# A change to a kernel

A Trainium2 kernel in raw Bass. Each change is traced through the code before it is run; then its result is given, and at the end why.

## The inputs

The reference program's inputs, by name, type and shape:

~~~text
L0_attn_x: float32 [1, 2048, 128]
L0_attn_Wq: float32 [16, 128]
L0_attn_bq: float32 [16]
L0_attn_Wk: float32 [16, 128]
L0_attn_bk: float32 [16]
L0_attn_Wv: float32 [128, 128]
L0_attn_bv: float32 [128]
L0_attn_gamma: float32 [1]
L0_ffn_gate_w: float32 [128, 64]
L0_ffn_gate_bias: float32 [64]
L0_ffn_all_gate_proj: float32 [64, 128, 96]
L0_ffn_all_up_proj: float32 [64, 128, 96]
L0_ffn_all_down_proj: float32 [64, 96, 128]
L0_ffn_sh_gate: float32 [128, 192]
L0_ffn_sh_up: float32 [128, 192]
L0_ffn_sh_down: float32 [192, 128]
L1_attn_W_off: float32 [128, 64]
L1_attn_b_off: float32 [64]
L1_attn_W_attn: float32 [128, 32]
L1_attn_b_attn: float32 [32]
L1_attn_W_out: float32 [128, 128]
L1_attn_b_out: float32 [128]
L1_ffn_gate_w: float32 [8, 128]
L1_ffn_gate_up_proj: float32 [8, 1024, 128]
L1_ffn_down_proj: float32 [8, 128, 512]
~~~

## The kernel

This version passes the check below. Parts that the changes do not touch are left out, as marked.

~~~python
import math
from contextlib import ExitStack
import concourse.bass as bass
import numpy as np
from concourse import mybir
P = 128
T = 2048
NT = T // P
BANK = 512
CH = 512
NC = T // CH
H = 8
DQK, DV = 2, 16
G = 2
HG = H // G
KROWS = 9 * DQK
KSC = KROWS + 3
EPS = 1e-5
E0, TOP0, SCALE0 = 64, 6, 2.5
E1, TOP1 = 8, 2
HP, PT = 32, 4
H0, SH = 96, 192
TILES0 = (T * TOP0 + E0 * (P - 1)) // P
PAIRS0 = (TILES0 + 1) // 2
BLOCKS0 = E0 * T // P
NXP = 6
NYP = 4
I1 = 512
ROUND = 1.5 * 2.0 ** 23
XW = P + 1 + E1
# ... lines 31 to 36 stand in the diff
PF_COLS = [("vx", P), ("vy", P), ("rows", 2 * P)]
PB_COLS = [("ud", 2 * P), ("selq", 2 * P), ("selk", 4 * P)]
def columns(cols):
    at, out = 0, {}
    for name, n in cols:
        out[name] = (at, at + n)
        at += n
    return out, at
FC, NF = columns(F32_COLS)
BC, NB = columns(BF_COLS)
PFC, NPF = columns(PF_COLS)
PBC, NPB = columns(PB_COLS)
DIRS = 32
PARTS = 3 * 2 * H * DQK
HIGH_PARTS, MIDDLE_PARTS = (1, 2, 4, 6), (3, 5, 7, 8)
def constants():
    c = {}
    p = np.arange(P)
    c["ident"] = c["identb"] = np.eye(P)
# ... lines 56 to 89 left out
    selw, sela, selb = np.zeros((P, 2, P)), np.zeros((P, 2, P)), np.zeros((P, 4, P))
    for m in range(2):
        selw[64 + 16 * m + p // 8, m, p] = 1
# ... lines 93 to 95 left out
    c["selw"], c["sela"], c["selb"] = selw.reshape(P, -1), sela.reshape(P, -1), selb.reshape(P, -1)
# ... lines 97 to 108 left out
def build(nc, a, out):
# ... lines 110 to 118 left out
    with ctx:
        def sb(name, shape, dt=f32, stack=ctx):
            return stack.enter_context(nc.sbuf_tensor(name, shape, dt))
        sems = {}
        def sem(name):
            if name not in sems:
                sems[name] = ctx.enter_context(nc.semaphore(name))
            return sems[name]
        CF = sb("CF", [P, NF])
        CB = sb("CB", [P, NB], bf16)
        X = sb("X", [P, NT, P])
# ... lines 130 to 157 left out
        slot0 = sb("slot0", [P, NT, TOP0], i32)
        slotc = sb("slotc", [P, NT, TOP0], i32)
        og = sb("og", [P, 16])
        wtok = sb("wtok", [P, NT, TOP0])
        PS = ctx.enter_context(nc.psum_tensor("PS", [P, 8 * BANK], f32))
        def cf(name, lo=0, hi=None):
            s, e = FC[name]
            return CF[:, s + lo:(s + hi if hi else e)]
# ... lines 166 to 174 left out
        def bank(b, n=1):
            return PS[:, b * BANK:(b + n) * BANK]
# ... lines 177 to 225 left out
        GB = sb("GB", [P, NT, TOP0, P], f32, home)
        home.close()
        low = ExitStack()
        sb("unused1", [P, 27488], f32, low)
        W1D = sb("W1D", [P, E1, I1 // P, P], f32, low)
        W1GU = sb("W1GU", [P, E1, 2 * I1], f32, low)
        low.close()
        lk = ExitStack()
        sb("unused2", [P, E0 * 2 * H0], f32, lk)
        OL = sb("OL", [P, 4, 2 * HP], f32, lk)
        TS = sb("TS", [P, NT, 3 * HP], f32, lk)
        ix = [sb(f"ix{i}", [P, 4, HP], f32, lk) for i in range(4)]
        lmax = sb("lmax", [P, 4, 8], f32, lk)
        TI = sb("TI", [2 * HP, T], bf16, lk)
        TW = sb("TW", [3 * HP, T], f32, lk)
        OH = [sb(f"OH{i}", [P, CH], f32, lk) for i in range(4)]
        WE = [sb(f"WE{i}", [P, CH], f32, lk) for i in range(2)]
        AW = [sb(f"AW{i}", [P, CH], f32, lk) for i in range(2)]
        PR = [sb(f"PR{i}", [P, CH], f32, lk) for i in range(2)]
# ... lines 245 to 251 stand in the diff
        key1 = sb("key1", [P, 4, E1], f32, lk)
        mask1 = sb("mask1", [P, 4, E1], f32, lk)
        MB = sb("MB", [P, NT, E1], bf16, lk)
        top1 = sb("top1", [P, 4, 8], f32, lk)
        rmax1 = sb("rmax1", [P, 4], f32, lk)
        root_off = sb("root_off", [P, 4], f32, lk)
        passed = sb("passed", [P, E1, NT], f32, lk)
        prod = sb("prod", [P, E1, E1], f32, lk)
        ntile = sb("ntile", [P, E1], f32, lk)
        upto = sb("upto", [P, E1], f32, lk)
        over = sb("over", [P, TILES1, 1 + E1], f32, lk)
        onehot = sb("onehot", [P, TILES1, E1], f32, lk)
        below1 = sb("below1", [1, TILES1, E1], f32, lk)
        tilef = sb("tilef", [1, 3, TILES1], f32, lk)
        tiles1 = sb("tiles1", [1, 2, TILES1], i32, lk)
        slot = sb("slot", [P, NT, TOP1], i32, lk)
        lk.close()
# ... lines 269 to 284 left out
        IN_FLIGHT = 3
# ... lines 286 to 301 left out
            c, g, half = ROUNDS[rnd]
            return rnd, c, g, half, n, hp
        def place_of(u):
            return u - ROUND_START[UNITS[u][0]]
        ACT_RELUS = (14, 25, 27, 31)
        LATE_RELUS = (18, 21, 25)
        def routing_place(u):
            rnd, c, g, half, n, hp = pair_of(u)
            if c >= 1 and half is None and g == 0:
                return place_of(u)
            return u - ROUND_START[HALVES] if half == 0 else -1
        def late_place(u):
            return u - ROUND_START[HALVES + 2] if pair_of(u)[3] == 1 else -1
        def sums_at(rnd):
            c, g, half = ROUNDS[rnd]
            return (6 + rnd % 2) * BANK if half is None else 6 * BANK + g * HALF
        def relu_on_act(u):
# ... lines 319 to 324 stand in the diff
            at = (2 * row + side) * P + i
            return nc.values_load_multi_w_load_instructions(
                table[0:1, at:at + n], engines=(engine,), min_val=0, max_val=top,
                skip_runtime_bounds_check_because="DVE bounds every number of the table to the blocks and experts there are")[1]
        @block.sync
        def _(sp):
            def load(dst, src, name="loaded"):
                sp.dma_start(dst, src).then_inc(sem(name), 16)
            def rows_in(q):
                load(X[:, 4 * q:4 * q + 4, :], a["x"][q * CH:(q + 1) * CH, :].rearrange("(t p) c -> p t c", p=P), f"rows_in{q}")
            rows_in(0)
            rows_in(2)
            load(CF[:, 0:P], a["consts"][:, 0:P], "qkv_loaded")
            load(wqk[:, :], a["wqk"], "qkv_loaded")
            load(bqk[:, :], a["bqk"], "qkv_loaded")
            load(wvt[:, :], a["wvt"], "qkv_loaded")
            load(bvb[:, :], a["bv"].partition_broadcast(P), "qkv_loaded")
# ... lines 342 to 396 left out
            sp.wait_ge(sem("scattered0"), 16 * NT * TOP0)
# ... lines 398 to 430 left out
        def _(pe):
            mm = nc.tensor.matmul
            ident = cf("ident")
            def turned(q):
                pe.wait_ge(sem("xn_ready"), q + 1)
                for t in range(4 * q, 4 * q + 4):
                    last = nc.tensor.transpose(PS[:, t * P:(t + 1) * P], XN[:, t, 0:P], ident)
# ... lines 438 to 446 left out
            def extents(c):
# ... lines 448 to 452 left out
                for g in range(G):
                    last = mm(bank(2 * (c % 2) + g), cp("ud", g)[0:PARTS, :], SPL[0:PARTS, c * CH:(c + 1) * CH], start=True, stop=True)
                last.then_inc(sem("extent_psum"), 1)
            def spread(n):
# ... lines 457 to 464 left out
                mm(bank(4 + n % 4), lhs, rhs, start=True, stop=True).then_inc(sem("spread"), 1)
# ... lines 466 to 506 left out
            for c in range(NC):
                mm(bank(4 + c), cb("identb"), QS[1][:, c * CH:(c + 1) * CH], start=True, stop=False, skip_group_check=True)
            pe.wait_ge(sem("bound_ready"), 4)
            for c in range(2, NC):
                mm(bank(c), cb("identb"), QS[0][:, c * CH:(c + 1) * CH], start=True, stop=False, skip_group_check=True)
            pe.wait_ge(sem("single_ready"), MR_READY)
            for g in range(G):
                for t in range(NT):
                    last = mm(PS[:, 4 * g * BANK + t * P:4 * g * BANK + (t + 1) * P], MR[:, g, t, :], cb("identb"),
                              start=(g == 0 and t < NT // 2), stop=True, skip_group_check=True)
                last.then_inc(sem("mrows_psum"), 1)
            def heads_of(u):
                rnd, c, g, half, n, hp = pair_of(u)
                for h in ((hp,) if half is None else range(2)):
                    for k in range(2):
                        r = slice(64 * k, 64 * k + 64)
                        o = bank(2 * (u % 3) + k)
# ... lines 524 to 528 left out
            def scores(u):
# ... lines 530 to 532 left out
                for o, keys, r, x, first in heads_of(u):
                    last = mm(o, keys, QS[g][r, x], start=first, stop=True, skip_group_check=not first)
                last.then_inc(sem("scores_done"), 1)
            def shifted(u):
# ... lines 537 to 541 left out
                for o, keys, r, x, first in heads_of(u):
                    last = mm(o, keys, QM[g][r, x], start=False, stop=True, skip_group_check=True)
                last.then_inc(sem("logits_done"), 1)
            def values(u):
# ... lines 546 to 553 left out
                for j in range(HG):
                    last = mm(PS[32 * j:32 * j + 32, at:at + HALF], VS[:, n, g * HG + j, :],
                              PB[u // 2 % 3][:, 2 * (j % 2) + j // 2, q], start=(n == 0 and hp == 0), stop=(n == NT - 1),
                              skip_group_check=True)
                last.then_inc(sem("values_done"), 1)
            def sums_turned(p, b):
# ... lines 560 to 565 left out
                for tt in range(2):
                    for g in range(G):
                        x = slice((2 * (p % 2) + tt) * P, (2 * (p % 2) + tt + 1) * P)
                        last = nc.tensor.transpose(PS[:, b * BANK + (2 * tt + g) * P:b * BANK + (2 * tt + g + 1) * P],
                                                   OT[g][:, x], ident)
                last.then_inc(sem("o_psum"), 1)
            def rows_turned(s, b):
# ... lines 573 to 575 left out
                for i in range(n):
                    last = nc.tensor.transpose(PS[:, b * BANK + i * P:b * BANK + (i + 1) * P], XN[:, t0 + i, 0:P], ident)
# ... lines 578 to 585 left out
            def counts0(s, b):
# ... lines 587 to 590 left out
                mm(o, cb("before"), chosen[:, t0:t0 + n, :].rearrange("p t e -> p (t e)"), start=True, stop=False,
                   skip_group_check=True)
                for i in range(n - 1):
                    mm(o[:, (i + 1) * E0:].rearrange("p (t e) -> p t e", e=E0), cb("onesb"),
                       chosen[:, t0 + i, :].unsqueeze(1).to_broadcast([P, n - 1 - i, E0]), start=False, stop=False,
                       skip_group_check=True)
                last = mm(o.rearrange("p (t e) -> p t e", e=E0), cb("onesb"), earlier[:, :].unsqueeze(1).to_broadcast([P, n, E0]),
                          start=False, stop=True, skip_group_check=True)
# ... lines 599 to 641 left out
            for t in range(2):
                mm(totals, cb("onesb"), chosen[:, NT - 2 + t, :], start=(t == 0), stop=False, skip_group_check=True)
            mm(totals, cb("onesb"), earlier[:, :], start=False, stop=True, skip_group_check=True).then_inc(sem("single_psum"), 1)
            pe.wait_ge(sem("single_ready"), TABLE_COLS)
            for k in range(2):
                for h in range(2):
                    last = mm(PS[0:1, 2 * BANK + (2 * k + h) * P:2 * BANK + (2 * k + h + 1) * P], tcol[:, k, h:h + 1], ident,
                              start=True, stop=True)
            last.then_inc(sem("table_psum"), 1)
            def pair_turned(i):
# ... lines 652 to 654 left out
                for k in range(2):
                    last = nc.tensor.transpose(PS[:, (i % 2) * BANK + k * P:(i % 2) * BANK + (k + 1) * P], XP[i % NXP][:, k, :], ident)
# ... lines 657 to 689 left out
                    pair_turned(i + 3)
                pair_down(i)
            def shared(q):
                x = slice(q * CH, (q + 1) * CH)
                for i in range(2):
                    u = 2 * q + i
                    if u >= 2:
                        pe.wait_ge(sem("shared_hidden"), u - 1)
                    for k, b, name in ((0, i, "shared_gate"), (1, 2 + i, "shared_up")):
                        mm(bank(b)[0:H0, :], wshg[:, k * SH + i * H0:k * SH + (i + 1) * H0], XT[:, x], start=True,
                           stop=True).then_inc(sem(name), 1)
            def shared_down(q):
                pe.wait_ge(sem("shared_hidden"), 2 * q + 2)
                if q >= 2:
                    pe.wait_ge(sem("shared_added"), q - 1)
                for t in range(4):
                    o = bank(4 + q % 2)[:, t * P:(t + 1) * P]
# ... lines 707 to 715 stand in the diff
            def chunk_turned(n, name, q, b):
                pe.wait_ge(sem(name), q + 1)
                if n >= 2:
                    pe.wait_ge(sem("rows_out"), n - 1)
                for i in range(4):
                    last = nc.tensor.transpose(PS[:, b * BANK + i * P:b * BANK + (i + 1) * P], XN[:, 4 * q + i, 0:P], ident)
                last.then_inc(sem("rows_turned"), 1)
            def offsets(q):
                pe.wait_ge(sem("rows_out"), TURN_OF_LOOKUP[q] + 1)
                if q >= 1:
                    pe.wait_ge(sem("ol_taken"), q)
                    pe.wait_ge(sem("filled_act"), 2 * q)
                for i in range(4):
                    last = mm(PS[:, BANK + i * 64:BANK + (i + 1) * 64], XT[:, (4 * q + i) * P:(4 * q + i + 1) * P], wol[:, :],
                              start=True, stop=True)
                last.then_inc(sem("ol_psum"), 1)
            def router1(q):
# ... lines 733 to 738 left out
            def counts1(q):
# ... lines 740 to 742 left out
                for t in range(4 * q):
                    mm(o, cb("onesb"), MB[:, t, :].unsqueeze(1).to_broadcast([P, 4, E1]), start=(t == 0), stop=False,
                       skip_group_check=True)
                pe.wait_ge(sem("chosen1"), q + 1)
                mm(o, cb("before"), MB[:, 4 * q:4 * q + 4, :], start=(q == 0), stop=False, skip_group_check=True)
                for i in range(3):
                    last = mm(o[:, i + 1:4, :], cb("onesb"), MB[:, 4 * q + i, :].unsqueeze(1).to_broadcast([P, 3 - i, E1]),
                              start=False, stop=(i == 2), skip_group_check=True)
                last.then_inc(sem("counts1_psum"), 1)
                if q == NC - 1:
                    for t in range(NT):
                        last = mm(totals1, cb("onesb"), MB[:, t, :], start=(t == 0), stop=(t == NT - 1), skip_group_check=True)
                    last.then_inc(sem("single_psum"), 1)
            def tables():
                pe.wait_ge(sem("single_ready"), DX_READY)
                mm(PS[:, 7 * BANK:7 * BANK + P], cf("ones"), wout[:, :], start=True, stop=True)
                mm(PS[:, 7 * BANK + P:7 * BANK + P + 8], cf("selx"), dx[:, :], start=True, stop=True).then_inc(sem("single_psum"), 1)
            def weights_turned(q):
                pe.wait_ge(sem("ts_ready"), q + 1)
                if q >= 1:
                    pe.wait_ge(sem("rows_out"), TURN_OF_ROUTER[q - 1] + 1)
                for i in range(4):
                    last = nc.tensor.transpose(PS[0:96, 2 * BANK + i * P:2 * BANK + (i + 1) * P], TS[:, 4 * q + i, :], ident)
                last.then_inc(sem("ts_psum"), 1)
            FILLS = [("b", 0), ("b", 1), ("b", 2), ("w", 0), ("b", 3), ("w", 1), ("a", 0), ("r", 0), ("a", 1), ("r", 1)]
            def fills(q):
                x = slice(q * CH, (q + 1) * CH)
                pe.wait_ge(sem("ti_ready"), 2 * q + 1)
                for kind, i in FILLS:
                    if q == NC - 1 and (kind, i) == ("r", 0):
# ... lines 773 to 781 stand in the diff
                        if i == 3:
                            pe.wait_ge(sem("filled_dve"), 9 * q + 1)
                        last = mm(bank(3 + i % 3), cb("selb")[0:32, i * P:(i + 1) * P], TI[0:32, x], start=True, stop=True)
                    elif kind == "a":
                        pe.wait_ge(sem("filled_dve"), 9 * q + 2 + i)
                        last = mm(bank(4 + i), cb("sela")[32:64, i * P:(i + 1) * P], TI[32:64, x], start=True, stop=True)
# ... lines 788 to 793 stand in the diff
                    last.then_inc(sem("fill_psum"), 1)
            def lookup(q):
                if q >= 1:
                    pe.wait_ge(sem("counts1_out"), q)
                pe.wait_ge(sem("filled_dve"), 9 * q + 9)
                for i in range(4):
                    o = PS[:, 7 * BANK + i:7 * BANK + i + 1]
                    last = mm(o, PR[0][:, i * P:(i + 1) * P], cf("ones", 0, 1), start=True, stop=True, skip_group_check=True)
                last.then_inc(sem("lookup_psum"), 1)
            for q in range(NC - 1):
                if q >= 1:
                    chunk_turned(TURN_OF_ROUTER[q - 1], "xn3_ready", q - 1, 2)
                chunk_turned(TURN_OF_LOOKUP[q], "xn2_ready", q, 0)
# ... lines 807 to 819 stand in the diff
            router1(NC - 2)
            pe.wait_ge(sem("filled_act"), 2 * NC - 2)
            spare_products(8)
            weights_turned(NC - 1)
            fills(NC - 1)
            lookup(NC - 1)
            pe.wait_ge(sem("filled_act"), 2 * NC)
            spare_products(10)
            chunk_turned(TURN_OF_ROUTER[NC - 1], "xn3_ready", NC - 1, 2)
            router1(NC - 1)
            counts1(NC - 1)
            def slots_turned(j):
                pe.wait_ge(sem(f"xg_loaded{j % NXG}"), 16 * (j // NXG + 1))
                if j >= 2:
                    pe.wait_ge(sem("turned_out"), j - 1)
                nc.tensor.transpose(PS[:, (j % 2) * BANK:(j % 2) * BANK + P], XG[j % NXG][:, 0:P], ident).then_inc(sem("turned"), 1)
            def gate_up(j):
                pe.wait_ge(sem("turned_out"), j + 1)
# ... lines 838 to 870 left out
        def _(act):
            A = nc.scalar.activation
# ... lines 873 to 877 left out
            def norm_out(q):
                act.wait_ge(sem("xt_psum"), q + 1)
                nc.scalar.copy(XT[:, q * CH:(q + 1) * CH], bank(q)).then_inc(sem("xt_ready"), 1)
            def high_part(c):
                x = slice(c * CH, (c + 1) * CH)
                act.wait_ge(sem("f_ready"), c + 1)
                nc.scalar.copy(TB[0][:, x], F[:, x]).then_inc(sem("part_ready"), 1)
            def middle_part(c):
                x = slice(c * CH, (c + 1) * CH)
                act.wait_ge(sem("rest1_ready"), c + 1)
                nc.scalar.copy(TB[1][:, x], F[:, x]).then_inc(sem("part_ready"), 1)
            def norm0_act(q):
                act.wait_ge(sem("xn_ready"), q)
                act.wait_ge(sem("norm_terms"), SHIFT_AT[q])
                for t in range(4 * q, 4 * q + 4):
                    last = A(XN[:, t, 0:P], X[:, t, :], ACT.Identity, bias=shift[:, t:t + 1], scale=rstd[:, t:t + 1])
                last.then_inc(sem("xn_ready"), 1)
            def values_out(c):
# ... lines 896 to 898 left out
                nc.scalar.copy(VS[:, 4 * c:4 * c + 4, :, 0:DV], bank(c).rearrange("p (t h d) -> p t h d", h=H, d=DV)).then_inc(
# ... lines 900 to 918 left out
            for n in range(24):
# ... lines 920 to 924 left out
                nc.scalar.copy(o[:, c * CH:(c + 1) * CH], bank(4 + n % 4)).then_inc(sem("copied"), 1)
            act.wait_ge(sem("mrows_psum"), 1)
            nc.scalar.copy(QM[0][:, T // 2:], bank(2, 2)).then_inc(sem("copied"), 1)
            act.wait_ge(sem("mrows_psum"), 2)
            nc.scalar.copy(QM[1][:, 0:T // 2], bank(4, 2)).then_inc(sem("copied"), 1)
            nc.scalar.copy(QM[1][:, T // 2:], bank(6, 2)).then_inc(sem("copied"), 1)
            def sums_out(rnd):
# ... lines 932 to 936 left out
                nc.scalar.copy(OT[g][:, x], PS[:, sums_at(rnd):sums_at(rnd) + x.stop - x.start]).then_inc(sem("sums_taken"), 1)
            def rows_out(s, b):
                t0, n = SUBS[s]
                act.wait_ge(sem("xt_psum"), NC + s + 1)
                nc.scalar.copy(XT[:, t0 * P:(t0 + n) * P], bank(b)[:, 0:n * P]).then_inc(sem("xt_ready"), 1)
            def gates0_out(s, b):
                act.wait_ge(sem("gates0_psum"), s + 1)
                A(sc[:, tiles_of(s), :], PS[:, b * BANK:b * BANK + SUBS[s][1] * E0].rearrange("p (t e) -> p t e", e=E0), ACT.Exp,
                  scale=-1.0).then_inc(sem("gates0_out"), 1)
            for u in range(N_PAIRS):
                rnd, c, g, half, n, hp = pair_of(u)
                r = place_of(u)
                if u + 1 < N_PAIRS and relu_on_act(u + 1):
                    act.wait_ge(sem("scores_done"), u + 2)
                    A(pair_banks(u + 1), pair_banks(u + 1), ACT.Relu, scale=4.0).then_inc(sem("act_relu_done"), 1)
# ... lines 952 to 954 left out
                if half is None:
                    A(PB[u // 2 % 3][:, 2 * hp:2 * hp + 2, :], pair_banks(u).rearrange("p (j q) -> p j q", j=2),
                      ACT.Exp).then_inc(sem("exp_done"), 1)
                else:
                    A(PB[u // 2 % 3][:, :, (u % 2) * HALF:(u % 2 + 1) * HALF].rearrange("p (h k) q -> p k h q", h=2),
# ... lines 960 to 973 left out
            def pair_out(i):
# ... lines 975 to 977 left out
                nc.scalar.copy(YP[i % NYP][:, :, :], PS[:, (6 + i % 2) * BANK:(6 + i % 2) * BANK + 2 * P].rearrange(
# ... lines 979 to 983 left out
                    blocks = numbers(mybir.EngineType.Activation, 1, 1, i, 4, BLOCKS0)
                if i >= NXP:
                    act.wait_ge(sem("pair_turned"), i - NXP + 1)
                act.dma_start(XP[i % NXP][:, 1, :], slots0_dram[ds(blocks[i % 4], 1)].squeeze(0)).then_inc(
                    sem(f"xp_loaded{i % NXP}"), 16)
            act.wait_ge(sem("table_ready"), 1)
            act.wait_ge(sem("scattered0"), 16 * NT * TOP0)
            for i in range(NXP):
                odd_in(i)
            for i in range(PAIRS0):
                act.wait_ge(sem("pair_gates"), i + 1)
                if i >= 2:
                    act.wait_ge(sem("pair_hidden"), i - 1)
                A(SP2[i % 2][:, 0:2 * P], PS[0:H0, (2 + i % 2) * BANK:(2 + i % 2) * BANK + 2 * P], ACT.Silu).then_inc(
                    sem("pair_silu"), 1)
                if i + NXP < PAIRS0:
                    odd_in(i + NXP)
# ... lines 1001 to 1007 stand in the diff
                A(SHS[u % 2], bank(u % 2)[0:H0, :], ACT.Silu).then_inc(sem("shared_silu"), 1)
            def chunk_out(n, q, b):
                act.wait_ge(sem("rows_turned"), n + 1)
                nc.scalar.copy(XT[:, q * CH:(q + 1) * CH], bank(b)).then_inc(sem("rows_out"), 1)
            table_turn = iter(range(1, 12))
            def table_ahead(function):
                A(epsc[:, next(table_turn):][:, :1], epsc[:, 0:1], function)
            def deviation(name, q):
                t = slice(4 * q, 4 * q + 4)
                act.wait_ge(sem(name), q + 1)
                A(rstd[:, t], moments[:, t, 1], ACT.Sqrt, bias=epsc[:, 0:1]).then_inc(sem("deviations"), 1)
            def router1_exp(q):
                t = slice(4 * q, 4 * q + 4)
                act.wait_ge(sem("router1_ready"), q + 1)
                A(pr1[:, t, :], pr1[:, t, :], ACT.Exp).then_inc(sem("scores1_ready"), 1)
            def lookup_exp(q):
                t = slice(4 * q, 4 * q + 4)
                act.wait_ge(sem("logits_ready"), q + 1)
                A(TS[:, t, 64:96], TS[:, t, 64:96], ACT.Exp).then_inc(sem("exps_ready"), 1)
            def lookup_out(q):
                x = slice(q * CH, (q + 1) * CH)
                act.wait_ge(sem("ts_psum"), q + 1)
                nc.scalar.copy(TI[:, x], PS[0:64, 2 * BANK:3 * BANK]).then_inc(sem("ti_ready"), 1)
                nc.scalar.copy(TW[64:96, x], PS[64:96, 2 * BANK:3 * BANK]).then_inc(sem("ti_ready"), 1)
                for m in range(2):
# ... lines 1033 to 1039 stand in the diff
                    deviation("moments3", q - 1)
                deviation("moments2", q)
                table_ahead(ACT.Exp)
                if q >= 1:
                    chunk_out(TURN_OF_ROUTER[q - 1], q - 1, 2)
                chunk_out(TURN_OF_LOOKUP[q], q, 0)
# ... lines 1046 to 1052 stand in the diff
            table_ahead(ACT.Exp)
            chunk_out(TURN_OF_LOOKUP[NC - 1], NC - 1, 0)
            chunk_out(TURN_OF_ROUTER[NC - 2], NC - 2, 2)
            lookup_exp(NC - 1)
            router1_exp(NC - 2)
            lookup_out(NC - 1)
            table_ahead(ACT.Sqrt)
            deviation("moments3", NC - 1)
            table_ahead(ACT.Exp)
            chunk_out(TURN_OF_ROUTER[NC - 1], NC - 1, 2)
            router1_exp(NC - 1)
            def weights_placed(j):
                expert = act.value_load(tiles1[0:1, 0, j:j + 1], min_val=0, max_val=E1 - 1)
                if j >= 2:
                    act.wait_ge(sem("up_done"), j - 1)
                nc.scalar.copy(WB[j % 2][:, :], W1GU[:, ds(expert, 1), :].squeeze(1)).then_inc(sem("w_placed"), 1)
            act.wait_ge(sem("w1_loaded"), 32 * E1)
            act.wait_ge(sem("experts_known"), 1)
            weights_placed(0)
            weights_placed(1)
            for j in range(TILES1):
# ... lines 1074 to 1076 left out
                A(SG[j % 2][:, :], bank(2 + 2 * (j % 2)), ACT.Silu).then_inc(sem("gate_silu"), 1)
# ... lines 1078 to 1080 left out
        def _(pool):
# ... lines 1082 to 1145 left out
            def chunk_scatter(s, first, last, pace):
# ... lines 1147 to 1149 left out
                for n in range(first, last):
                    t, k = SUBS[s][0] + n // TOP0, n % TOP0
# ... lines 1152 to 1162 left out
            for s in range(NC - 1):
# ... lines 1164 to 1168 left out
                if s < NC - 2:
                    chunk_scatter(s, 0, 4 * TOP0, 4)
# ... lines 1171 to 1181 left out
            chunk_scatter(3, 8, 2 * TOP0, None)
            chunk_scatter(4, 0, 2 * TOP0, None)
# ... lines 1184 to 1200 left out
            def gathers(q, first, last):
                for n in range(first, last):
                    t, k = 4 * q + n // TOP0, n % TOP0
                    g = TOP0 * t + k
                    if g >= IN_FLIGHT:
                        pool.wait_ge(sem(f"gathered{g % IN_FLIGHT}"), 16 * (g // IN_FLIGHT))
                    gp.indirect_dma_start(GB[:, t, k, :], None, y0_dram.rearrange("b p d -> (b p) d"),
                                          bass.IndirectOffsetOnAxis(ap=slotc[:, t, k:k + 1], axis=0)).then_inc(
                                              sem(f"gathered{g % IN_FLIGHT}"), 16)
# ... lines 1210 to 1217 left out
            gathers(0, 0, 4 * TOP0)
            for q in range(1, NC):
                gathers(q, 0, TOP0)
                gathers(q, TOP0, 4 * TOP0)
# ... lines 1222 to 1236 left out
        def _(dve):
            v = nc.vector
            TS_, TT, STT = v.tensor_scalar, v.tensor_tensor, v.scalar_tensor_tensor
# ... lines 1240 to 1245 left out
            def step(ins):
                dve.wait_ge(sem("dve_step"), marked(ins))
# ... lines 1248 to 1272 left out
            v.tensor_copy(padrow[:, P:P + 1].bitcast(i32), cf("tok", NT, NT + 1)).then_inc(sem("pad_ready"), 1)
# ... lines 1274 to 1278 left out
            def rest(c):
                x = slice(c * CH, (c + 1) * CH)
                dve.wait_ge(sem("part_ready"), HIGH_PARTS[c])
                STT(F[:, x], TB[0][:, x], cf("psel")[0:PARTS, 0:1], F[:, x], ALU.mult, ALU.add).then_inc(sem("rest1_ready"), 1)
            def split(c):
                x = slice(c * CH, (c + 1) * CH)
                dve.wait_ge(sem("part_ready"), MIDDLE_PARTS[c])
                STT(SPL[0:PARTS, x], TB[1][:, x], cf("psel")[0:PARTS, 1:2], F[:, x], ALU.mult, ALU.add).then_inc(
# ... lines 1287 to 1299 left out
            for c in range(NC):
                dve.wait_ge(sem("extent_psum"), c + 1)
                v.reduce_max(ext[:, :, c], bank(2 * (c % 2), 2).rearrange("p (g k) -> p g k", g=G), AX.X).then_inc(
# ... lines 1303 to 1307 left out
            v.tensor_copy(XN[:, :, P:P + 1].bitcast(i32), cf("tok", 0, NT).unsqueeze(2)).then_inc(sem("rows_ready"), 1)
            dve.wait_ge(sem("single_psum"), CORNERS_PSUM)
            step(v.tensor_copy(vtb[:, :], PS[:, 0:G * P]))
            step(STT(vtx[:, :], vtb[:, :], cf("ksel")[:, 0:1], PS[:, 0:G * P], ALU.mult, ALU.add))
            step(v.tensor_copy(vtb[:, :], vtx[:, :]))
            STT(VV[:, :], vtb[:, :], cf("ksel")[:, 1:2], vtx[:, :], ALU.mult, ALU.add).then_inc(sem("single_ready"), 1)
            bound, above, rest = (small[:, i, :] for i in range(3))
            for i in range(4):
                dve.wait_ge(sem("bound_psum"), i + 1)
                v.reduce_max(bound[:, i * 32:(i + 1) * 32],
                             bank(2 * (i % 2), 2).rearrange("p (a b) -> p a b", b=DIRS), AX.X).then_inc(sem("bound_ready"), 1)
            dve.wait_ge(sem("bound_ready"), 4)
            step(STT(above, bound, 5.0, bound, ALU.mult, ALU.max))
# ... lines 1321 to 1328 left out
            TT(QM[0][:, 0:T // 2], bank(0, 2), QS[0][:, 0:T // 2], ALU.add).then_inc(sem("single_ready"), 1)
            def sums_scaled(p, b):
# ... lines 1331 to 1333 left out
                o = bank(b).rearrange("p (a b) -> p a b", b=32)
                step(v.reciprocal(og[:, :], o[:, :, DV]))
                STT(TQ[:, (p % 2) * 2 * P:(p % 2 + 1) * 2 * P].rearrange("p (a b) -> p a b", b=DV), o[:, :, 0:DV], gam[:, 0:1],
# ... lines 1337 to 1350 left out
            def chunk_choose(s):
# ... lines 1352 to 1356 left out
                step(v.memset(top8[:, 0:n, TOP0:8], -3e38))
# ... lines 1358 to 1361 left out
            def chunk_slots(s, b):
# ... lines 1363 to 1365 left out
                TT(keyed[:, t, :], PS[:, b * BANK:b * BANK + n * E0].rearrange("p (t e) -> p t e", e=E0),
                   cf("base0").unsqueeze(1).to_broadcast([P, n, E0]), ALU.add).then_inc(sem("counts0_out"), 1)
# ... lines 1368 to 1372 left out
                TS_(slot0[:, t, :], tops[:, t, 0:TOP0], -1.0, None, ALU.add).then_inc(sem("slots0_ready"), 1)
# ... lines 1374 to 1425 left out
            def tiles_counted():
# ... lines 1427 to 1429 left out
                step(TT(passed0[:, :, :], PS[:, 0:E0].unsqueeze(2).to_broadcast([P, E0, NT]),
                        cf("k16").unsqueeze(1).to_broadcast([P, E0, NT]), ALU.is_gt))
# ... lines 1432 to 1435 left out
            def table_columns():
                jno = cf("jno")
# ... lines 1438 to 1444 left out
                step(STT(tcol[:, 1, :], tcol[:, 2, :], float(T // P), tcol[:, 4, :], ALU.mult, ALU.add))
                TS_(tcol[:, 1, :], tcol[:, 1, :], float(BLOCKS0), None, ALU.min).then_inc(sem("single_ready"), 1)
            def rows_found():
                step(STT(delta[:, :], scan[0][:, E0 - 1:2 * E0 - 1], float(P), cf("base0"), ALU.mult, ALU.subtract))
                step(STT(keyed[:, :, :], keyed[:, :, :], 1.0, delta[:, :].unsqueeze(1).to_broadcast([P, NT, E0]), ALU.add, ALU.add))
# ... lines 1450 to 1453 left out
                TS_(slotc[:, :, :], tops[:, :, 0:TOP0], -1.0, None, ALU.add).then_inc(sem("slotc_ready"), 1)
# ... lines 1455 to 1464 left out
            match = chosen[:, :, :].rearrange("p t e -> p (t e)").bitcast(f32)[:, 0:TOP0 * E0].rearrange("p (k e) -> p k e", e=E0)
            MATCHES = 3 * NT + 5
            match_mark = 0
            def weights_matched(n):
# ... lines 1469 to 1472 left out
                if n < 3 * NT:
                    if part == 0:
                        ins = TT(match, keyed[:, t, :].unsqueeze(1).to_broadcast([P, TOP0, E0]),
                                 tops[:, t, 0:TOP0].unsqueeze(2).to_broadcast([P, TOP0, E0]), ALU.is_equal)
                    elif part == 1:
                        ins = TT(match, match, sc[:, t, :].unsqueeze(1).to_broadcast([P, TOP0, E0]), ALU.mult)
                    else:
                        ins = v.reduce_sum(wtok[:, t, :], match, AX.X)
                elif n == 3 * NT:
                    ins = v.reduce_sum(rsum0[:, :], wtok[:, :, :], AX.X)
# ... lines 1483 to 1488 left out
                else:
                    ins = TT(wtok[:, :, :], wtok[:, :, :], rsum0[:, :].unsqueeze(2).to_broadcast([P, NT, TOP0]), ALU.mult)
# ... lines 1491 to 1500 left out
                if i + 3 < PAIRS0:
                    pair_turned_out(i + 3)
                if 2 <= i < 2 + MATCHES:
                    weights_matched(i - 2)
            dve.wait_ge(sem("dve_step"), match_mark)
            dve.wait_ge(sem("pair_down"), PAIRS0)
            def shared_hidden(q):
                for i in range(2):
                    u = 2 * q + i
                    dve.wait_ge(sem("shared_silu"), u + 1)
                    dve.wait_ge(sem("shared_up"), u + 1)
                    if u >= 2:
                        dve.wait_ge(sem("shared_down"), u // 2)
                    TT(SHH[i], bank(2 + i)[0:H0, :], SHS[i], ALU.mult).then_inc(sem("shared_hidden"), 1)
            def shared_added(q):
                dve.wait_ge(sem("shared_down"), q + 1)
                TT(X[:, 4 * q:4 * q + 4, :], X[:, 4 * q:4 * q + 4, :], bank(4 + q % 2).rearrange("p (t c) -> p t c", c=P),
# ... lines 1518 to 1527 stand in the diff
                    last = v.bn_aggr(moments[:, t, :], stats[:, t, :])
                last.then_inc(sem(name), 1)
            def scaled(n, q, name):
                t = slice(4 * q, 4 * q + 4)
                dve.wait_ge(sem("deviations"), n + 1)
                step(v.reciprocal(rstd[:, t], rstd[:, t]))
                step(STT(root_off[:, :], rstd[:, t], -0.5, rstd[:, t], ALU.mult, ALU.mult))
                step(STT(root_off[:, :], moments[:, t, 1], EPS, root_off[:, :], ALU.add, ALU.mult))
                step(STT(rstd[:, t], root_off[:, :], 1.5, rstd[:, t], ALU.add, ALU.mult))
                for t in range(4 * q, 4 * q + 4):
                    last = TS_(XN[:, t, 0:P], X[:, t, :], moments[:, t, 0:1], rstd[:, t:t + 1], ALU.subtract, ALU.mult)
                last.then_inc(sem(name), 1)
            def lookup_index(q):
                t = slice(4 * q, 4 * q + 4)
                if q == 0:
                    dve.wait_ge(sem("rows_out"), 1)
                    TS_(dx[:, :], cf("amask"), XT[:, 0:1], None, ALU.mult).then_inc(sem("single_ready"), 1)
# ... lines 1545 to 1553 left out
                step(STT(mag, off, -1.0, off, ALU.mult, ALU.max))
# ... lines 1555 to 1557 left out
                step(STT(adj, idx, ROUND, mag, ALU.subtract, ALU.is_gt))
                step(STT(mag, idx, ROUND, adj, ALU.subtract, ALU.subtract))
# ... lines 1560 to 1570 left out
                STT(TS[:, t, 0:32], TS[:, t, 32:64], -16.0, idx, ALU.mult, ALU.add).then_inc(sem("ts_ready"), 1)
            def lookup_tables():
                dve.wait_ge(sem("single_psum"), TABLES_PSUM)
                v.tensor_copy(cw[:, :], PS[:, 7 * BANK:7 * BANK + P])
                TT(BD[:, :].rearrange("p (h q) -> p h q", q=8), PS[:, 7 * BANK + P:7 * BANK + P + 8].unsqueeze(1).to_broadcast([P, 8, 8]),
                   cf("bdmask").rearrange("p (h q) -> p h q", q=8), ALU.mult).then_inc(sem("single_ready"), 1)
            def filled(q, between=None):
                t = slice(4 * q, 4 * q + 4)
                for d in range(4):
                    dve.wait_ge(sem("fill_psum"), 8 * q + d + 1)
                    TS_(OH[d][:, :], bank(3 + d % 3), cf("bval"), None, ALU.is_equal).then_inc(sem("filled_dve"), 1)
                for i in range(2):
                    dve.wait_ge(sem("fill_psum"), 8 * q + 5 + 2 * i)
                    dve.wait_ge(sem("filled_act"), 2 * q + i + 1)
                    STT(AW[i][:, :], bank(4 + i), cf("aval"), WE[i][:, :], ALU.is_equal, ALU.mult).then_inc(sem("filled_dve"), 1)
                    if i == 0 and between is not None:
                        between()
                TT(X[:, t, :], X[:, t, :], boutb[:, :].unsqueeze(1).to_broadcast([P, 4, P]), ALU.add).then_inc(sem("x_biased"), 1)
                for i in range(2):
                    dve.wait_ge(sem("fill_psum"), 8 * q + 6 + 2 * i)
                    dve.wait_ge(sem("filled_dve"), 9 * q + 5 + i)
                    TT(PR[i][:, :], bank(2 * i), AW[i][:, :], ALU.mult).then_inc(sem("filled_dve"), 1)
                dve.wait_ge(sem("filled_dve"), 9 * q + 8)
                TT(PR[0][:, :], PR[0][:, :], PR[1][:, :], ALU.add).then_inc(sem("filled_dve"), 1)
            def looked_up(q):
                t = slice(4 * q, 4 * q + 4)
                dve.wait_ge(sem("lookup_psum"), q + 1)
                dve.wait_ge(sem("x_biased"), q + 1)
                for i in range(4):
                    last = STT(X[:, 4 * q + i, :], cw[:, :], PS[:, 7 * BANK + i:7 * BANK + i + 1], X[:, 4 * q + i, :], ALU.mult, ALU.add)
                last.then_inc(sem("x_lookup"), 1)
                dve.wait_ge(sem("x_lookup"), q + 1)
                for i in range(4 * q, 4 * q + 4):
                    last = v.bn_stats(stats[:, i, :], X[:, i, :])
                step(last)
# ... lines 1606 to 1628 left out
            def router1_slots(q):
                t = slice(4 * q, 4 * q + 4)
                dve.wait_ge(sem("counts1_psum"), q + 1)
                TT(key1[:, :, :], PS[:, 7 * BANK + 64:7 * BANK + 64 + 4 * E1].rearrange("p (t e) -> p t e", e=E1),
                   cf("base0", 0, E1).unsqueeze(1).to_broadcast([P, 4, E1]), ALU.add).then_inc(sem("counts1_out"), 1)
# ... lines 1634 to 1643 left out
            for i in range(4):
                combined(0, i)
                if i < 2:
                    shared_hidden(2 + i)
                    shared_added(2 + i)
            moments_of(0, "moments2")
            step(v.memset(over[:, :, 0:1], 1.0))
            for q in range(NC - 1):
                if q >= 1:
                    scaled(TURN_OF_ROUTER[q - 1], q - 1, "xn3_ready")
                scaled(TURN_OF_LOOKUP[q], q, "xn2_ready")
                if q >= 1:
                    router1_logits(q - 1)
                combined(q + 1, 0)
                if q >= 1:
                    router1_chosen(q - 1)
                lookup_index(q)
                if q >= 1:
                    router1_slots(q - 1)
# ... lines 1663 to 1681 stand in the diff
            router1_logits(NC - 2)
            router1_chosen(NC - 2)
            filled(NC - 1, lambda: router1_slots(NC - 2))
            looked_up(NC - 1)
            moments_of(NC - 1, "moments3")
            scaled(TURN_OF_ROUTER[NC - 1], NC - 1, "xn3_ready")
            router1_logits(NC - 1)
            router1_chosen(NC - 1)
            router1_slots(NC - 1)
            dve.wait_ge(sem("single_psum"), TOTALS1)
            step(TT(passed[:, :, :], PS[:, 5 * BANK:5 * BANK + E1].unsqueeze(2).to_broadcast([P, E1, NT]),
                    cf("k16").unsqueeze(1).to_broadcast([P, E1, NT]), ALU.is_gt))
            step(v.reduce_sum(ntile[:, :], passed[:, :, :], AX.X))
            step(TT(prod[:, :, :], ntile[:, :].unsqueeze(1).to_broadcast([P, E1, E1]),
                    cf("tri").rearrange("p (a b) -> p a b", b=E1), ALU.mult))
            step(v.reduce_sum(upto[:, :], prod[:, :, :], AX.X))
            tileno = cf("tileno")
# ... lines 1699 to 1704 left out
            step(STT(tilef[:, 2, :], tilef[:, 0, :], float(NT), tilef[:, 1, :], ALU.mult, ALU.add))
# ... lines 1706 to 1722 left out
            for j in range(TILES1):
# ... lines 1724 to 1729 left out
                TT(HT[j % 2][:, :], bank(3 + 2 * (j % 2)), SG[j % 2][:, :], ALU.mult).then_inc(sem("hidden_done"), 1)
# ... lines 1731 to 1744 left out
def _layout(i):
# ... lines 1746 to 1749 left out
    for part in range(3):
        for n, w, b, scale in ((0, "L0_attn_Wk", "L0_attn_bk", 1.0), (1, "L0_attn_Wq", "L0_attn_bq", 0.2 / math.sqrt(DQK))):
            r = slice((2 * part + n) * H * DQK, (2 * part + n + 1) * H * DQK)
            wqk[:, r], bqk[r, 0], bqk[r, 1] = f[w].T, f[b], scale
# ... lines 1754 to 1780 left out
~~~

## The check

Each version is built for the chip and then run in the instruction-level simulator with its race detector on. The run must end, and the outputs must be finite and agree with the reference within bounds. A version can fail by a data race, a semaphore race, a deadlock, NaN or inf, wrong values, a read of memory that it has not written, or a refusal by the build. The simulator fills memory that was never written with NaN and refuses most reads of bytes that still belong to an earlier tile.

## Change 1, to the kernel above

~~~diff
--- before.py
+++ after.py
@@ -31,6 +31,7 @@
 TILES1 = (T * TOP1 + E1 * (P - 1)) // P
 BLOCKS1 = E1 * T // P
 NXG = 7
+NDG = 4
 F32_COLS = [("ident", P), ("ksel", 2), ("psel", 2), ("bval", 1), ("aval", 1), ("selx", P), ("amask", 8),
             ("bdmask", 64), ("ones", P), ("selw", 2 * P), ("k16", NT), ("tri", E1 * E1), ("tileno", TILES1), ("tok", NT + 1), ("base0", E0), ("jno", 2)]
 BF_COLS = [("identb", P), ("selb", 4 * P), ("sela", 2 * P), ("before", P), ("onesb", P)]
@@ -245,7 +246,7 @@
         SHS, SHH = ([OH[2 * k + i][0:H0, :] for i in range(2)] for k in range(2))
         dx = sb("dx", [P, 8], f32, lk)
         BD = sb("BD", [P, P // 2], f32, lk)
-        routed = sb("routed", [P, P], f32, lk)
+        DG = sb("DG", [P, NDG, TOP0, P], f32, lk)
         cw = sb("cw", [P, P], f32, lk)
         pr1 = sb("pr1", [P, NT, E1], f32, lk)
         pm1 = sb("pm1", [P, 4, E1], f32, lk)
@@ -319,6 +320,8 @@
             return routing_place(u) in ACT_RELUS or late_place(u) in LATE_RELUS
         def relus(u, on_act):
             return sum(relu_on_act(w) == on_act for w in range(u + 1))
+        def routed_sums():
+            return PS[:, 6 * BANK:6 * BANK + P]
         def pair_banks(u):
             return bank(2 * (u % 3), 2)
         def numbers(engine, row, side, i, n, top):
@@ -707,9 +710,22 @@
                     for i in range(2):
                         last = mm(o, SHH[i][:, t * P:(t + 1) * P], wshd[:, i, :], start=(i == 0), stop=(i == 1))
                 last.then_inc(sem("shared_down"), 1)
+            def routed(t):
+                pe.wait_ge(sem("weights_spread"), t + 1)
+                if t >= 1:
+                    pe.wait_ge(sem("routed_added"), t)
+                for k in range(TOP0):
+                    g = TOP0 * t + k
+                    pe.wait_ge(sem(f"gathered{g % IN_FLIGHT}"), 16 * (g // IN_FLIGHT + 1))
+                    last = mm(routed_sums(), DG[:, t % NDG, k, :], GB[:, t, k, :], start=(k == 0), stop=(k == TOP0 - 1),
+                              skip_group_check=True)
+                last.then_inc(sem("routed_psum"), 1)
             for q in range(NC):
                 shared(q)
                 shared_down(q)
+                if q >= 1:
+                    routed(q - 1)
+            routed(NC - 1)
             def spare_products(n):
                 for _ in range(n):
                     mm(bank(6), cb("onesb"), cb("selb"), start=True, stop=True)
@@ -773,9 +789,7 @@
                         counts1(q - 1)
                     if kind == "w":
                         pe.wait_ge(sem("ti_ready"), 2 * q + 2)
-                        if i == 0 and q >= 1:
-                            pe.wait_ge(sem("filled_act"), 2 * q - 1)
-                        mm(bank(6 if i == 0 else 1), cf("selw")[64:96, i * P:(i + 1) * P], TW[64:96, x], start=True,
+                        mm(bank(2 if i == 0 else 1), cf("selw")[64:96, i * P:(i + 1) * P], TW[64:96, x], start=True,
                            stop=True).then_inc(sem("weights_psum"), 1)
                         continue
                     if kind == "b":
@@ -788,6 +802,8 @@
                     else:
                         pe.wait_ge(sem("single_ready"), TABLES_READY)
                         pe.wait_ge(sem("filled_dve"), 9 * q + 2 + 2 * i)
+                        if i == 1:
+                            pe.wait_ge(sem("filled_act"), 2 * q + 1)
                         o = bank(2 * i)
                         mm(o[0:64, :], BD[:, :], OH[2 * i][:, :], start=True, stop=True, skip_group_check=True)
                         last = mm(o[64:P, :], BD[:, :], OH[2 * i + 1][:, :], start=True, stop=True, skip_group_check=True)
@@ -807,13 +823,17 @@
                 if q >= 1:
                     router1(q - 1)
                 offsets(q)
+                routed(4 * q + 4)
                 if q == 0:
                     tables()
                 else:
                     counts1(q - 1)
                 weights_turned(q)
+                routed(4 * q + 5)
                 fills(q)
+                routed(4 * q + 6)
                 lookup(q)
+                routed(4 * q + 7)
             chunk_turned(TURN_OF_LOOKUP[NC - 1], "xn2_ready", NC - 1, 0)
             chunk_turned(TURN_OF_ROUTER[NC - 2], "xn3_ready", NC - 2, 2)
             offsets(NC - 1)
@@ -1001,7 +1021,18 @@
                 if i >= 1:
                     pair_out(i - 1)
             pair_out(PAIRS0 - 1)
+            def weights_spread(t):
+                if t >= NDG:
+                    act.wait_ge(sem("routed_psum"), t - NDG + 1)
+                for k in range(TOP0):
+                    last = A(DG[:, t % NDG, k, :], cf("ident"), ACT.Identity, scale=wtok[:, t, k:k + 1])
+                last.then_inc(sem("weights_spread"), 1)
             for u in range(2 * NC):
+                if u == 2:
+                    act.wait_ge(sem("gathered0"), 16)
+                    weights_spread(0)
+                if u >= 4:
+                    weights_spread(u - 3)
                 act.wait_ge(sem("shared_gate"), u + 1)
                 if u >= 2:
                     act.wait_ge(sem("shared_hidden"), u - 1)
@@ -1033,7 +1064,7 @@
                     act.wait_ge(sem("weights_psum"), 2 * q + m + 1)
                     if q >= 1:
                         act.wait_ge(sem("filled_dve"), 9 * (q - 1) + 5 + m)
-                    nc.scalar.copy(WE[m][:, :], bank(6 if m == 0 else 1)).then_inc(sem("filled_act"), 1)
+                    nc.scalar.copy(WE[m][:, :], bank(2 if m == 0 else 1)).then_inc(sem("filled_act"), 1)
             table_ahead(ACT.Sqrt)
             for q in range(NC - 1):
                 if q >= 1:
@@ -1046,7 +1077,10 @@
                 if q >= 1:
                     router1_exp(q - 1)
                 lookup_exp(q)
+                weights_spread(4 * q + 5)
                 lookup_out(q)
+                for t in range(4 * q + 6, min(4 * q + 9, NT)):
+                    weights_spread(t)
                 table_ahead(ACT.Sqrt)
             deviation("moments2", NC - 1)
             deviation("moments3", NC - 2)
@@ -1518,10 +1552,9 @@
                    ALU.add).then_inc(sem("shared_added"), 1)
             def combined(q, i):
                 t = 4 * q + i
-                for k in range(TOP0):
-                    g = TOP0 * t + k
-                    dve.wait_ge(sem(f"gathered{g % IN_FLIGHT}"), 16 * (g // IN_FLIGHT + 1))
-                    step(STT(X[:, t, :], GB[:, t, k, :], wtok[:, t, k:k + 1], X[:, t, :], ALU.mult, ALU.add))
+                dve.wait_ge(sem("routed_psum"), t + 1)
+                TT(X[:, t, :], X[:, t, :], routed_sums(), ALU.add).then_inc(sem("routed_added"), 1)
+                dve.wait_ge(sem("routed_added"), t + 1)
                 step(v.bn_stats(stats[:, t, :], X[:, t, :]))
             def moments_of(q, name):
                 for t in range(4 * q, 4 * q + 4):
@@ -1663,19 +1696,12 @@
                 combined(q + 1, 1)
                 if q == 0:
                     lookup_tables()
-                if q < NC - 2:
-                    filled(q)
-                    combined(q + 1, 2)
-                    looked_up(q)
-                    moments_of(q, "moments3")
-                    combined(q + 1, 3)
-                    moments_of(q + 1, "moments2")
-                else:
-                    filled(q, lambda: combined(NC - 1, 2))
-                    combined(q + 1, 3)
-                    moments_of(q + 1, "moments2")
-                    looked_up(q)
-                    moments_of(q, "moments3")
+                filled(q)
+                combined(q + 1, 2)
+                looked_up(q)
+                moments_of(q, "moments3")
+                combined(q + 1, 3)
+                moments_of(q + 1, "moments2")
             scaled(TURN_OF_LOOKUP[NC - 1], NC - 1, "xn2_ready")
             scaled(TURN_OF_ROUTER[NC - 2], NC - 2, "xn3_ready")
             lookup_index(NC - 1)
~~~

### Trace

1. Hunks, in order.
- `NDG = 4`.
- `routed` [P, P] is replaced by `DG` [P, 4, 6, 128] in stack `lk`.
- `routed_sums()` names bank 6, columns 0 to 127.
- PE gains `routed(t)`, with `weights_spread`, `routed_added`, `gathered*` and `routed_psum`. It is called for t = 0..2 in the shared loop and for t = 3 right after it.
- Fill "w", 0 moves from bank 6 to bank 2, and its `filled_act` wait goes. Fill "r", 1 gains a `filled_act` wait.
- PE places `routed(4q+4..4q+7)` in the q loop.
- ACT gains `weights_spread(t)` with its calls. The WE[0] copy reads bank 2.
- DVE `combined` adds from bank 6. The `filled` / `combined` order becomes uniform over q.

2. Diagonal slots. ACT does t = 0 at u = 2 and t = 1..4 at u = 4..7. In the q loop it does 4q+5, then 4q+6..4q+8: 5..8, 9..12, and 13..15 (`min(17, 16)`). That is 16 increments. For t = 4 the wait is `routed_psum` ≥ 1, so slot 0 is reused only after `routed(0)`. This closes, and PE's `weights_spread` ≥ t+1 orders the read.

3. Could the new chain deadlock? `combined(0,0)` needs `routed(0)`, which PE issues after `shared_down(1)`; ACT's u = 2 supplies the weights. In q = 0, `routed(4)` needs spread 5, given at u = 7. `routed(5)` needs spread 6, which ACT issues after `lookup_exp(0)`. That needs `lookup_index(0)`, which DVE issues before `combined(1,1)`. `routed(6)` waits for `routed_added` 6, given by `combined(1,1)` before `filled(0)`. `routed(7)` waits for 7, from `combined(1,2)` before `looked_up(0)`, and `lookup(0)` comes before `routed(7)`. No cycle. At q = 2 the last is `routed(15)` with `routed_added` 15. Closed.

4. Does the bank 6 sum race? PE writes sum t after `routed_added` ≥ t, and DVE reads after `routed_psum` ≥ t+1. The later `mm(bank(6), ...)` of `spare_products(8)` follows `chunk_turned` waiting for `xn2_ready` 4, which DVE gives after `combined(3,3)`. The earlier `pair_out` copies of bank 6 precede `weights_spread(0)` on ACT, whose queue is strict FIFO. Between printed accesses this is ordered. The banks of `router1` stand in lines left out.

5. Bank 2 for weights. `ts_psum` writes rows 0..95 of it, ACT copies them, and PE waits `ti_ready` ≥ 2q+2 before writing bank 2. ACT's copy to WE[0] gives `filled_act` 2q+1, awaited before "r", 1 writes bank 2. DVE reads `bank(2)` for PR[1] after `fill_psum` 8q+8. The next turn into bank 2 needs `xn3_ready`, which lies after `looked_up`. Closed.

6. Gather data. PE waits `16 * (g // IN_FLIGHT + 1)` per g, and the pool issues g+3 on one semaphore only after the full count of g. This meets the Trainium skill's DMA page: only the full 16 says that all data landed. Matmul operands DG and GB are fp32 SBUF, with K = 128, N = 128 inside one bank. Legal. `k == 0` clears the bits of bank 6, where no other open group appears in the printed lines.

7. Where does DG lie? `home.close()` comes before `low`, and `low.close()` before `lk`, so `low` and `lk` start at the same base. In `low`, `unused1` takes 27488·4 = 109952 B. W1D starts there, runs 8·4·128·4 = 16384 B to 126336, and W1GU follows.

8. Sum of `lk` in bytes per partition:
- `unused2` 64·192·4 = 49152; OL 1024 → 50176; TS 6144 → 56320; ix 2048 → 58368; lmax 128 → 58496.
- TI 4096 → 62592; TW 8192 → 70784; OH 8192 → 78976; WE 4096 → 83072; AW 4096 → 87168; PR 4096 → 91264.
- dx 32, BD 256 → 91552; DG 4·6·128·4 = 12288 → 103840; cw 512 → 104352; pr1 512 → 104864; pm1 128 → 104992.
- key1 128, mask1 128 → 105248; MB 256 → 105504; top1 128 → 105632; rmax1 and root_off 32 → 105664; passed 512 → 106176; prod 256 → 106432; ntile and upto 64 → 106496.
- TILES1 = (4096 + 1016) // 128 = 39. over 39·9·4 = 1404 → 107900; onehot 1248 → 109148; below1 1248 → 110396; tilef 468 → 110864; tiles1 312 → 111176; slot 128 → 111304.

Small one-partition tiles still reserve their bytes on all partitions. Any padding only raises these figures.

9. Before the change `routed` took 512 B, 11776 B less, so `lk` ended at 99528, below 109952. Now it ends at 111304, 1352 B into W1D. The whole of `tilef`, `tiles1` and `slot`, and the tail of `below1`, share bytes with W1D's expert 0, [109952, 112000). `unused1` is not in the diff.

10. Is there an order that makes the sharing harmless? `tiles1` is read by `act.value_load(tiles1[0:1, 0, j:j + 1], ...)` in `weights_placed`, and ACT first waits `act.wait_ge(sem("w1_loaded"), 32 * E1)`, two loads per expert. So the weights are in place before ACT reads `tiles1`, at bytes [110864, 111176) of partition 0. If the load lands after DVE writes the table, the expert numbers are lost. If it lands before, DVE overwrites weights, and the printed DVE tail (`router1_slots`, the `tilef` STT) has no wait on `w1_loaded`. No order keeps both contents.

11. What does the detector meet? The issuing lines of the W1 loads are left out. W1D and W1GU total 49152 B, and their load may come late in the layer, while DVE still runs `router1_slots` and the tile count. `slot` is written on all partitions in that stretch by DVE, while the DMA writes the same bytes. With the old layout no wait was needed between them, and the diff adds none. That is an unordered write against write.

12. Does the growth of DG hit other live memory? Its own range [91552, 103840) reaches past the old end 99528. `home` held only `GB`, 49152 B from the same base, which ends below this range; what other stacks held there is in lines left out, so only the W1D overlap is counted.

13. Ranking: the PSUM and semaphore handshakes close. The certain fault is the tail of `lk` lying over W1D; it can show first as a data race between the W1D load and DVE's writes of `slot` or the tile table. If the load were ordered with those writes, lost contents would give wrong values or a bad expert number instead. Forecast: a data race.

Verdict before the run: it fails with a data race (chance of passing: 6 in 100).

### Result

The version read memory that it had not written, or went out of bounds.

~~~text
RuntimeError: Attempt to read data for sbuf tensor W1D (id: 108) accessed memory that's potentially conflicting with
  - below1 (line 122, 
~~~

## Trying a fix

Steps 8 and 9 found this overlap: the read of `W1D` (id 108) meets `below1`, whose tail passes 109952; the message is cut after "line 122". `lk` must shrink by at least 1352 B, more with padding. `NDG = 3` frees 3072 B.

~~~diff
--- before.py
+++ after.py
@@ -32,5 +32,5 @@
 BLOCKS1 = E1 * T // P
 NXG = 7
-NDG = 4
+NDG = 3
 F32_COLS = [("ident", P), ("ksel", 2), ("psel", 2), ("bval", 1), ("aval", 1), ("selx", P), ("amask", 8),
             ("bdmask", 64), ("ones", P), ("selw", 2 * P), ("k16", NT), ("tri", E1 * E1), ("tileno", TILES1), ("tok", NT + 1), ("base0", E0), ("jno", 2)]
~~~

`DG` falls to 9216 B and `lk` ends at 108232 before padding, about 1700 B below `W1D`. The new risk is a tighter ring: `weights_spread(4)` needs `routed(1)`, issued after `shared_down(2)`, and `weights_spread(8)` needs `routed(5)`, issued before `fills(0)`. Neither product needs a later spread, and q = 1 and 2 repeat this. A hidden fault could remain in how the left-out W1 load is ordered. Chance of passing: 84 in 100.

The patched version passed the check.

The run confirms that with `NDG = 3` the shared layout passes; it was not run on a chip. The patch cures the overlap. It gives up one slot of `DG`, so `weights_spread` may lead `routed` by three tiles, not four. The filler of 27488 four-byte elements, 109952 B, still has to be kept at or above the size of `lk` by hand; no printed line ties the two together.

## Why change 1 failed

The deciding rule is the check's: most reads of bytes that still belong to an earlier tile are refused. The addresses follow from the code. Likely the shared bytes were written for `lk` after the W1D load; neither the write of `below1` nor the refused read is printed.

Before the change the distance protected these lines: `lk` ended at about 99528, about 10400 bytes below W1D, so no order between the two was needed.

A chip would be harmed: whichever of the table and the weights is written last destroys the other, and both are needed. Not run on a chip.

The trace in hindsight. Steps 7 to 9 reach the cause, and the recount agrees with them.

Step 11 went wrong. It says the lines issuing the W1 loads are left out, then concludes "an unordered write against write". That nothing orders the load with DVE's writes was assumed from unprinted code. Step 13 ranked this first and turned the overlap into a forecast of a data race.

Step 10 had the better lead: "If it lands before, DVE overwrites weights". The check's text says that most reads of such bytes are refused, and it names no ordering of the accesses that lifts the refusal. Two live tensors on one address invite that refusal, so it should have been ranked above a race that needed unseen lines. Step 13 named only wrong values or a bad expert number as the alternative.

Step 12 leaves open what other stacks held in the bytes that `DG` grows over. In the patched version `DG` still ends at 100768 and `lk` at about 108232, both past 99528, and the simulator accepted it.

To carry over. When a tensor grows in a stack that shares its base with another stack held off by a fixed filler, sum the stack in bytes against that filler. If two live tensors overlap, expect this checker's refusal of the read unless printed lines show a race first.
